# A change to a kernel

A Trainium2 kernel in raw Bass. Each change is traced through the code before it is run; then its result is given, and at the end why.

## The inputs

From the reference program:

~~~python
kernel_name = 'mk_gnn_preln_d1_gnn_r8_425aab'
_drawn_inputs = setup_inputs
def setup_inputs(seed: int=0):
    np.random.seed(seed)
    _w = jnp.asarray
    def _rec_inputs():
        import jax
        import jax.numpy as jnp
        _gk = jax.random.key(seed)
        x = -0.000202 + 1 * jax.random.normal(jax.random.fold_in(_gk, 1), (12500, 128), jnp.float32)
        _s = jax.random.randint(jax.random.fold_in(_gk, 2), (100000,), 0, 12500, jnp.int32)
        _d = jax.random.randint(jax.random.fold_in(_gk, 3), (100000,), 0, 12500, jnp.int32)
        _loop = jnp.arange(12500, dtype=jnp.int32)
        src = jnp.concatenate([_s, _d, _loop])
        dst = jnp.concatenate([_d, _s, _loop])
        _o = jnp.argsort(dst, stable=True)
        src = src[_o]
        dst = dst[_o]
        edge_attr_16 = 0.000254156 + 0.999948 * jax.random.normal(jax.random.fold_in(_gk, 11), (212500, 16), jnp.float32)
        return (x, src, dst, edge_attr_16)
    x, src, dst, edge_attr_16 = _rec_inputs()
    def _L0_gnn_setup():
        import jax, jax.numpy as jnp
        import numpy as np
        N, E = (6250, 100000)
        D, ED, L = (128, 16, 3)
        key = jax.random.key(seed)
        ks = jax.random.split(key, 16)
        inp = {'x': jax.random.normal(ks[0], (N, D), jnp.float32), 'edge_index': jax.random.randint(ks[1], (2, E), 0, N, jnp.int64), 'edge_attr': jax.random.normal(ks[2], (E, ED), jnp.float32), 'enc_w': jax.random.normal(ks[3], (D, D), jnp.float32) / np.sqrt(D), 'enc_b': jnp.zeros((D,), jnp.float32), 'edge_w': jax.random.normal(ks[4], (L, ED, D), jnp.float32) / np.sqrt(ED), 'edge_b': jnp.zeros((L, D), jnp.float32), 'mlp_w1': jax.random.normal(ks[5], (L, D, 2 * D), jnp.float32) / np.sqrt(D), 'mlp_b1': jnp.zeros((L, 2 * D), jnp.float32), 'mlp_w2': jax.random.normal(ks[6], (L, 2 * D, D), jnp.float32) / np.sqrt(2 * D), 'mlp_b2': jnp.zeros((L, D), jnp.float32), 'eps': jnp.zeros((L,), jnp.float32), 'out_w': jax.random.normal(ks[7], (D * (L + 1), D), jnp.float32) / np.sqrt(D * (L + 1)), 'out_b': jnp.zeros((D,), jnp.float32)}
        return inp
    _L0_gnn_all = _L0_gnn_setup()
    _L0_gnn_in = {k: v for k, v in _L0_gnn_all.items() if k in ('enc_w', 'enc_b', 'edge_w', 'edge_b', 'mlp_w1', 'mlp_b1', 'mlp_w2', 'mlp_b2', 'eps', 'out_w', 'out_b')}
    del _L0_gnn_all
    return {'x': x, 'src': src, 'dst': dst, 'edge_attr_16': edge_attr_16, 'L0_gnn_enc_w': _L0_gnn_in['enc_w'], 'L0_gnn_enc_b': _L0_gnn_in['enc_b'], 'L0_gnn_edge_w': _L0_gnn_in['edge_w'], 'L0_gnn_edge_b': _L0_gnn_in['edge_b'], 'L0_gnn_mlp_w1': _L0_gnn_in['mlp_w1'], 'L0_gnn_mlp_b1': _L0_gnn_in['mlp_b1'], 'L0_gnn_mlp_w2': _L0_gnn_in['mlp_w2'], 'L0_gnn_mlp_b2': _L0_gnn_in['mlp_b2'], 'L0_gnn_eps': _L0_gnn_in['eps'], 'L0_gnn_out_w': _L0_gnn_in['out_w'], 'L0_gnn_out_b': _L0_gnn_in['out_b']}
def setup_inputs(seed=0):
    import zlib
    import numpy as np
    out = dict(_drawn_inputs(seed))
    spreads = {'L0_gnn_enc_b': (0.0, 0.1),
     'L0_gnn_edge_b': (0.0, 0.1),
     'L0_gnn_mlp_b1': (0.0, 0.1),
     'L0_gnn_mlp_b2': (0.0, 0.1),
     'L0_gnn_eps': (0.0, 0.1),
     'L0_gnn_out_b': (0.0, 0.1)}
    factors = {}
    for name, (base, spread) in spreads.items():
        noise = np.random.default_rng([zlib.crc32(name.encode()), seed]).standard_normal(out[name].shape)
        drawn = base * np.exp(spread * noise) if base else spread * noise
        out[name] = jnp.asarray(drawn.astype(out[name].dtype))
    for name, factor in factors.items():
        out[name] = (out[name] * factor).astype(out[name].dtype)
    return out
~~~

## The kernel

This version passes the check below. Parts that the changes do not touch are left out, as marked.

~~~python
import concourse.bass as bass
from concourse import mybir
from contextlib import ExitStack
P = 128
D = 128
KE = 16
WIN = 64
TG = 4
EP = P
HB = 8
RING = 16
UT = 4
UC = UT * P
XP = 20
# ... lines 15 to 23 stand in the diff
               eps, out_w, out_b, out, edges, nodes):
    f32, i32 = mybir.dt.float32, mybir.dt.int32
    ALU, ACT, AX = mybir.AluOpType, mybir.ActivationFunctionType, mybir.AxisListType
    NT = x_t.shape[1] // D
    NP = NT * P
    NI = NT // UT
    ND = (-(-nodes // P) - LAST) // UT
    NU = ND + 1
    NR = ND * UT + LAST
    NTR = -(-edges // EP)
    NG = -(-NTR // TG)
    GL = NTR - (NG - 1) * TG
    NFULL = (NG - 1) // RING
    REST = NG - NFULL * RING
    NTE = src_t.shape[1]
# ... lines 39 to 45 stand in the diff
    parts = [0, FIRST] + list(range(XP, NT + 1, XP))
    NPARTS = len(parts) - 1
    assert NT % XP == 0 and FIRST % UT == 0 and FIRST < XP and XP % UT == 0 and HC == 2 and NI > 8
    assert ND * UT + LAST == -(-nodes // P) and NB == -(-NG // HB) and NGP <= P * GR and NI <= NBU
    h_table = [nc.dram_tensor(f"h_table{u}", (NR * P, D), f32).ap() for u in range(2)]
    h_units = [h[0:ND * UC, :].rearrange("(i p j) d -> p i (j d)", p=P, j=UT) for h in h_table]
    h_last = [h[ND * UC:NR * P, :].rearrange("(p j) d -> p (j d)", j=LAST) for h in h_table]
    spans_dram = nc.dram_tensor("spans", (2, NGP), i32).ap()
    ctx = ExitStack()
    with ctx:
        def sb(name, shape, dt=f32):
            return ctx.enter_context(nc.sbuf_tensor(name, shape, dt))
        def sem(name):
            return ctx.enter_context(nc.semaphore(name))
        def sems(name, n):
            return [sem(f"{name}{i}") for i in range(n)]
        out_acc = sb("out_acc", [P, NT, D])
        agg_t = sb("agg_t", [P, NP + WIN])
        rows = sb("rows", [P, RING, TG, D])
# ... lines 65 to 70 stand in the diff
        span = sb("span", [NGP // GR, GR])
        spans_i = sb("spans_i", [NGP // GR, 2, GR], i32)
        base_row = sb("base_row", [1, NGP], i32)
# ... lines 74 to 86 left out
        iota = sb("iota", [P, WIN])
        iota_far = sb("iota_far", [P, WIN])
# ... lines 89 to 91 left out
        edgew = sb("edgew", [KA, L, TG * D])
# ... lines 93 to 97 left out
        outb = sb("outb", [P, D])
# ... lines 99 to 109 left out
        hid = sb("hid", [P, HC, UC])
        h_t = sb("h_t", [P, UC])
        h_n = sb("h_n", [P, UT, D])
# ... lines 113 to 115 left out
        early = rows[:, 8:12, :, :].rearrange("p r t d -> p (r t d)")
        dst_n = early[0:NGP // GR, 0:GR * TG * EP].bitcast(i32).rearrange("c (g e) -> c g e", g=GR)
        below = early[0:1, 0:NB * ND].rearrange("a (b i) -> a b i", i=ND)
        dst_i = rows[:, 12:16, :, :].rearrange("p r t d -> p (r t d)")[0:EP, 0:NTE].bitcast(i32)
        hot_flat = onehot[:, :, :, :].rearrange("p r t w -> p (r t w)")
# ... lines 121 to 133 stand in the diff
        s_x = sems("s_x", NPARTS)
        s_dst = sem("s_dst")
        s_dst_t = sem("s_dst_t")
# ... lines 137 to 140 left out
        s_zeroed = sem("s_zeroed")
        s_step = sem("s_step")
        s_eps = sem("s_eps")
        s_ready = sem("s_ready")
# ... lines 145 to 155 left out
        edge_bias = sem("edge_bias")
# ... lines 157 to 160 left out
        o0_added = sem("o0_added")
# ... lines 162 to 168 left out
        rows_ready = sem("rows_ready")
        seeded = sem("seeded")
        o_added = sem("o_added")
        stored = sem("stored")
        p_stored = sems("p_stored", 4)
        s_w = sem("s_w")
        idx_in = sem("idx_in")
        idx_late = sem("idx_late")
# ... lines 177 to 183 stand in the diff
        f_next, f_idx, f_attr, f_rows, f_got, f_e, f_hot, f_sum, f_msg, f_agg, f_add, f_shift, f_all = (
            sem(n) for n in ("f_next", "f_idx", "f_attr", "f_rows", "f_got", "f_e", "f_hot", "f_sum", "f_msg",
                             "f_agg", "f_add", "f_shift", "f_all"))
        s_out = sem("s_out")
# ... lines 188 to 197 left out
        def wait_apart(eng, s, n):
            eng.wait_ge(s, n)
            eng.sem_inc(s_passed[eng.engine], 1)
        def part_ahead(i):
            return (i + 7) // (XP // UT) + 1, (i + 7) % (XP // UT)
        def by_act(i):
            part, u = part_ahead(i)
            return u in (1, 2, 3) if part < NPARTS else i % 2 == 1
        def wait_copied(eng, i):
            alike = sum(by_act(j) == by_act(i) for j in range(i + 1))
            eng.wait_ge(p_copied_a if by_act(i) else p_copied_v, alike)
        def load_extra(eng):
            eng.wait_ge(s_ready, 1)
            return eng.value_load(extra[0:1, 0:1], min_val=0, max_val=NP // WIN + 1)
        def far_passes(eng, n, one_pass, after=None, before=None):
            with eng.If(n > 0):
                if before:
                    before()
                with eng.Fori(0, n):
                    one_pass()
                if after:
                    after()
        def load_unit(eng, hb):
            return eng.value_load(unit_at[0:1, bass.ds(hb, 1)], min_val=0, max_val=ND)
        def unit_before(unit):
            return nc.s_assert_within(unit - 1, 0, ND - 1, skip_runtime_bounds_check_because=(
                "the table holds 1 to ND or 0, and 0 is branched around"))
        def real_tiles(body, k):
            return GL if isinstance(body, int) and k == REST - 1 else TG
        def uses_of_slot(slot):
            return NFULL + (slot < REST)
        def uses_of_half(half):
            return NFULL + (REST > half * HB)
        def load_left(eng):
            return eng.value_load(unit_at[0:1, NBU:NBU + 1], min_val=0, max_val=ND)
        def nodes_left(eng, first, node_body, before=None):
            with eng.If(first < ND):
                if before:
                    before()
                with eng.Fori(first, ND) as i:
                    node_body(i)
        def load_x(eng, part):
            t = slice(parts[part], parts[part + 1])
            eng.dma_start(out_acc[:, t, :], x_t[:, t.start * D:t.stop * D].rearrange("p (t d) -> p t d", d=D))\
               .then_inc(s_x[part], 16)
        @block.sync
        def _(sp):
            for i in range(NI):
                wait_copied(sp, i)
                made = p_rows[i % 4].rearrange("p t d -> p (t d)")
                if i < ND:
                    sp.dma_start(h_units[0][:, i, :], made).then_inc(p_stored[i % 4], 16)
                else:
                    sp.dma_start(h_last[0], made[:, 0:LAST * D]).then_inc(p_stored[i % 4], 16)
# ... lines 252 to 258 stand in the diff
                    sp.dma_start(edgew[j * KE:(j + 1) * KE, :, cols], edge_w.rearrange("l k n -> k l n"))\
                      .then_inc(s_edgew, 16)
                    sp.dma_start(edgew[KA - 1:KA, :, cols], edge_b.rearrange("(a l) n -> a l n", a=1))\
                      .then_inc(s_edgew, 16)
                if i == 14:
                    sp.dma_start(encb[:, :], enc_b).then_inc(s_par, 16)
                    sp.dma_start(encb_row, enc_b.rearrange("d a -> a d")).then_inc(s_par, 16)
                    sp.dma_start(b1s[:, :], b1).then_inc(s_par, 16)
                    sp.dma_start(b2s[:, :], b2).then_inc(s_par, 16)
                if i == 16:
# ... lines 269 to 304 stand in the diff
            g.sem_inc(stored, 16)
            g.memset(ident[:, :], 0.0).then_inc(s_const, 1)
            g.iota(iota_i[:, :], pattern=[[1, WIN]], base=0, channel_multiplier=0).then_inc(s_const, 1)
            g.iota(ends_i[:, :], pattern=[[UC, ND]], base=UC, channel_multiplier=0).then_inc(s_const, 1)
            g.iota(block_i[:, :], pattern=[[1, NB]], base=0, channel_multiplier=0).then_inc(s_const, 1)
            g.memset(eps1[:, L:L + 1], 0.0).then_inc(s_const, 1)
            g.memset(lneps[:, :], 1e-5).then_inc(s_const, 1)
            g.memset(agg_t[:, NP:NP + WIN], 0.0).then_inc(s_const, 1)
# ... lines 313 to 315 left out
            g.affine_select(out=ident[:, :], in_=ident[:, :], compare_op=ALU.not_equal, fill=1.0, base=0,
                            pattern=[[-1, P]], channel_multiplier=1).then_inc(s_const, 1)
# ... lines 318 to 323 stand in the diff
                if i >= 4:
                    g.wait_ge(p_turn, i - 3)
                for j in range(1, UT):
                    t = i * UT + j
# ... lines 328 to 335 stand in the diff
                if l:
                    g.wait_ge(stored, l * NU * 16 + 16)
                def far_pass():
# ... lines 339 to 345 stand in the diff
                for group in range(NG):
                    slot = group % RING
                    if l == 0 and group == 0:
# ... lines 349 to 363 stand in the diff
            for s in (hid_ready, h_ready):
                act.sem_inc(s, N0)
            for part in range(NPARTS):
                load_x(act, part)
                if part == 1:
# ... lines 369 to 371 left out
            def roots(part):
                t = slice(parts[part], parts[part + 1])
                act.wait_ge(s_var, part + 1)
                nc.scalar.activation(std[:, t], var[:, t], ACT.Sqrt, bias=lneps[:, 0:1], scale=1.0 / D)\
                  .then_inc(s_std, 1)
            def normalise(i):
                if i * UT in parts:
                    act.wait_ge(s_norm, parts.index(i * UT) + 1)
# ... lines 380 to 397 left out
            for i in range(NI):
                keep_turned(i)
                part, u = part_ahead(i)
# ... lines 401 to 409 left out
            for i in range(NI):
# ... lines 411 to 426 left out
                tiles = UT if i < ND else LAST
                real = slice(i * UC, i * UC + tiles * P)
                seed = dict(func=ACT.Identity, bias=encb1[:, 0:1], scale=eps1[:, 0:1])
                last = nc.scalar.activation(by_tile(agg_t[:, real], tiles),
                                            enc_ps[i % 2][:, 0:tiles * P].rearrange("d (j p) -> d j p", j=tiles),
                                            **seed)
                if real.stop < (i + 1) * UC:
                    last = nc.scalar.activation(agg_t[:, real.stop:NP], enc_ps[i % 2][:, tiles * P:UC], **seed)
                last.then_inc(seeded0, 1)
# ... lines 436 to 442 stand in the diff
                act.dma_start(w2s[:, :, :], w2[l, :, :].rearrange("(c p) n -> p c n", p=D))\
                   .then_inc(s_w, 16)
            for l in range(L):
                load_weights(l)
                def relu_z(i, cols=UC):
                    n = i + l * NU
                    for c, ps in enumerate((zh_ps, zt_ps)):
                        wait_apart(act, z_done, n * HC + (c + 1 + N0))
# ... lines 451 to 453 left out
                def relu_h(i, cols=UC):
                    n = i + l * NU
                    act.wait_ge(h_done, n + (1 + N0))
                    act.wait_ge(o_done, n + N0)
# ... lines 458 to 500 stand in the diff
            pe.sem_inc(agg_done, S0)
            for s in (z_done, h_done, tr_done, o_done):
                pe.sem_inc(s, N0)
            pe.wait_ge(s_const, N_CONST)
            def turn(i):
# ... lines 506 to 509 left out
                for j in range(UT):
                    last = nc.tensor.transpose(turn_ps[i % 2][:, j * P:(j + 1) * P], p_hn[i % 4][:, j, :], ident[:, :])
                last.then_inc(p_turn, 1)
            def h0_rows(i):
# ... lines 514 to 516 left out
                for j in range(UT):
                    cols = slice((i * UT + j) * P, (i * UT + j + 1) * P)
                    last = nc.tensor.matmul(h_ps[i % 2][:, j * D:(j + 1) * D], agg_t[:, cols], encw[:, :],
                                            start=True, stop=True)
                last.then_inc(p_h, 1)
            def h0_turned(i):
                if i >= 2:
                    pe.wait_ge(seeded0, i - 1)
                nc.tensor.matmul(enc_ps[i % 2][:, :], encw[:, :], agg_t[:, i * UC:(i + 1) * UC], start=True, stop=True)\
# ... lines 526 to 535 stand in the diff
            pe.wait_ge(s_enc, 16)
            for i in range(NI):
                if i + 1 < NI:
                    turn(i + 1)
# ... lines 540 to 558 stand in the diff
            for l in range(L):
# ... lines 560 to 569 stand in the diff
                    pe.wait_ge(o_added, n + N0)
                    nc.tensor.matmul(zh_ps[:, 0:cols], w1s[:, 0:D], moving, start=True, stop=True).then_inc(z_done, 1)
                    pe.wait_ge(rows_ready, (L - 1) * NU + N0 if l == L - 1 else n + N0)
                    nc.tensor.matmul(zt_ps[:, 0:cols], w1s[:, D:2 * D], moving, start=True, stop=True).then_inc(z_done, 1)
                def node_h(i, cols=UC):
                    n = l * NU + i
                    for c in range(HC):
                        pe.wait_ge(hid_ready, n * HC + (c + 1 + N0))
                        last = nc.tensor.matmul(zh_ps[:, 0:cols], w2s[:, c, :], hid[:, c, 0:cols], start=(c == 0),
                                                stop=(c == HC - 1))
                    last.then_inc(h_done, 1)
                def node_out(i, tiles=UT):
                    n = l * NU + i
                    cols = by_tile(h_t[:, 0:tiles * P], tiles)
                    pe.wait_ge(h_ready, n + (1 + N0))
                    if l < L - 1:
                        for j in range(tiles):
                            last = nc.tensor.transpose(zt_ps[:, j * P:(j + 1) * P], cols[:, j, :], ident[:, :])
                        last.then_inc(tr_done, 1)
                    for j in range(tiles):
                        last = nc.tensor.matmul(zh_ps[:, j * D:(j + 1) * D], cols[:, j, :], outw[:, l + 1, :],
                                                start=True, stop=True)
                    last.then_inc(o_done, 1)
                def node_body(i):
                    node_z(i)
# ... lines 595 to 635 stand in the diff
                node_z(ND, LAST * P)
                node_h(ND, LAST * P)
# ... lines 638 to 644 stand in the diff
            v = nc.vector
            step = [0]
            def own(ins):
                step[0] += 1
                ins.then_inc(s_step, 1)
                dve.wait_ge(s_step, step[0])
            dve.wait_ge(s_const, N_CONST)
            def tile_stats(part, first, n):
                if first == 0:
                    dve.wait_ge(s_x[part], 16)
                for t in range(parts[part] + first, parts[part] + first + n):
                    v.bn_stats(stats[:, t, :], out_acc[:, t, :]).then_inc(s_stats, 1)
            def variance(part):
                t = slice(parts[part], parts[part + 1])
                dve.wait_ge(s_stats, parts[part + 1])
# ... lines 660 to 731 left out
            for i in range(NI):
                if not by_act(i):
                    copy_rows(i)
                part, u = part_ahead(i)
# ... lines 736 to 749 left out
            own(v.tensor_scalar(eps1[:, :], eps1[:, :], 1.0, None, ALU.add))
            own(v.tensor_tensor(encb1[:, :], encb[:, :], eps1[:, 0:1], ALU.mult))
            dve.sem_inc(s_eps, 1)
            dve.wait_ge(s_edgew, 32 * TG)
# ... lines 754 to 771 stand in the diff
                                       numbers[0:EP, :].unsqueeze(1).broadcast_to([EP, tiles, WIN]),
                                       dst_rel[0:EP, bass.ds(g * TG, tiles)].unsqueeze(2).broadcast_to([EP, tiles, WIN]),
                                       ALU.is_equal)
            def load_base(table, g):
# ... lines 776 to 782 stand in the diff
            def far_pass():
                v.tensor_scalar(iota_far[:, :], iota_far[:, :], float(WIN), None, ALU.add).then_inc(f_shift, 1)
                v.tensor_scalar(far_row[:, :], far_row[:, :], float(WIN), float(NP), ALU.add, ALU.min)\
                 .then_inc(f_shift, 1)
# ... lines 787 to 799 stand in the diff
                v.tensor_copy(far_row[:, :], base_row[:, :]).then_inc(f_shift, 1)
# ... lines 801 to 808 stand in the diff
                dve.wait_ge(seeded, l * NU + N0)
                def node_take(i, tiles=UT):
                    n = l * NU + i
                    if l < L - 1:
                        dve.wait_ge(tr_done, n + (1 + N0))
                        dve.wait_ge(stored, n * 16 + 16)
                        v.tensor_copy(h_n[:, 0:tiles, :], zt_ps[:, 0:tiles * P].rearrange("p (t d) -> p t d", d=D))\
                         .then_inc(rows_ready, 1)
                        v.tensor_scalar(agg_t[:, bass.ds(i * UC, tiles * P)], h_t[:, 0:tiles * P],
                                        eps1[:, l + 1:l + 2], None, ALU.mult).then_inc(seeded, 1)
                    dve.wait_ge(o_done, n + (1 + N0))
# ... lines 820 to 853 stand in the diff
                node_take(ND, LAST)
def _node_order(n):
    import numpy as np
    units = (-(-n // P) - LAST) // UT
    tiles = -(-n // (P * XP)) * XP
    order = np.arange(tiles * P).reshape(tiles, P).T.copy()
    for first, count in [(i * UT, UT) for i in range(units)] + [(units * UT, LAST)]:
        order[:, first:first + count] = first * P + np.arange(P * count).reshape(P, count)
    return order
def kernel(x, src, dst, edge_attr_16, L0_gnn_enc_w, L0_gnn_enc_b, L0_gnn_edge_w, L0_gnn_edge_b, L0_gnn_mlp_w1,
# ... lines 864 to 867 left out
    x, src, dst, ea = (np.asarray(a) for a in (x, src, dst, edge_attr_16))
# ... lines 869 to 907 left out
~~~

## The check

Each version is built for the chip and then run in the instruction-level simulator with its race detector on. The run must end, and the outputs must be finite and agree with the reference within bounds. A version can fail by a data race, a semaphore race, a deadlock, NaN or inf, wrong values, a read of memory that it has not written, or a refusal by the build. The simulator fills memory that was never written with NaN and refuses most reads of bytes that still belong to an earlier tile. The race detector takes semaphore waits and drains, with what follows from them, as order. Queue order serves between TensorE's matmuls and transposes, except in the row-tile case below; on another engine it does not order a compute instruction's write after an earlier compute instruction's read, whatever the distance. It also counts as data races, when nothing orders them, two engines on one PSUM bank and 32-partition quadrant, reads included; two matmuls from different row tiles of one tiling mode into one bank and quadrant; and two Pool instructions in which different Q7 cores both read or both write the same 16 partitions, the cores being counted from each operand's start partition. A wait on an engine's compute instruction covers its earlier compute instructions. Most reads of SBUF or PSUM bytes last written under another tensor's name are refused, padding included.

## Change 1, to the kernel above

~~~diff
--- before.py
+++ after.py
@@ -15,9 +15,11 @@
 FIRST = 8
 LAST = 2
 EARLY = 64
-NE_PS = 3
+NE_PS = 4
 NA_PS = 2
-NHOT = 4
+AHEAD = 8
+BATCH = 4
+NHOT = 2 * BATCH
 S0 = 32
 N0 = 4
 def gnn_kernel(nc, x_t, src_t, dst_t, dst_g, ea_t, enc_w, enc_b, edge_w, edge_b, w1, b1, w2, b2,
@@ -39,7 +41,9 @@
     NGP = NTE // TG
     NB = NGP // HB
     NBU = NG // HB
+    NQ = NG // BATCH
     L = w1.shape[0]
+    assert REST == RING and NG % (2 * BATCH) == 0 and RING == 2 * AHEAD and AHEAD == HB == 2 * BATCH
     HC = w1.shape[2] // D
     GR = 4
     KA = TG * KE + 1
@@ -65,6 +69,7 @@
         attr = [sb(f"attr{i}", [KA, HB * EP]) for i in range(2)]
         idx = sb("idx", [P, NTE], i32)
         far_idx = sb("far_idx", [P, TG], i32)
+        far_attr = sb("far_attr", [KA, EP])
         onehot = sb("onehot", [P, NHOT, TG, WIN])
         dst_rel = sb("dst_rel", [P, NTE])
         lo = sb("lo", [NGP // GR, 2, GR])
@@ -121,13 +126,12 @@
         base_all = hot_flat[:, 0:NGP].bitcast(i32)
         stats = hot_flat[:, NGP:NGP + 6 * NT].rearrange("p (t s) -> p t s", s=6)
         bank = [ctx.enter_context(nc.psum_tensor(f"bank{i}", [P, 512], f32)) for i in range(8)]
-        e_ps = bank[0:NE_PS]
-        agg_ps = bank[NE_PS:NE_PS + NA_PS]
-        iota_ps = bank[5][:, 0:WIN]
+        e_ps = [bank[i] for i in (0, 1, 2, 5)]
+        agg_ps = bank[3:3 + NA_PS]
+        iota_ps = [ps[:, BATCH * WIN:(BATCH + 1) * WIN] for ps in agg_ps]
         zh_ps, zt_ps = bank[6], bank[7]
-        turn_ps, enc_ps, h_ps = bank[0:2], bank[2:4], bank[4:6]
-        o0_ps = [bank[i] for i in (6, 7, 0, 1)]
-        outb_ps = bank[4]
+        turn_ps, enc_ps, h_ps = bank[0:2], bank[3:5], bank[6:8]
+        o0_ps = bank[6:8]
         s_par = sem("s_par")
         s_enc = sem("s_enc")
         s_edgew = sem("s_edgew")
@@ -177,7 +181,8 @@
         attr_in = sems("attr_in", 2)
         gathered = sems("gathered", RING)
         e_done = sem("e_done")
-        summed = sem("summed")
+        placed = sem("placed")
+        hot_made = sem("hot_made")
         relued = sem("relued")
         agg_done = sem("agg_done")
         added = sem("added")
@@ -252,7 +257,7 @@
                 if i == 12:
                     sp.dma_start(idx[0:EP, 0:EARLY], src_t[:, 0:EARLY]).then_inc(idx_in, 16)
                 if i == 18:
-                    sp.wait_ge(s_zeroed, 3)
+                    sp.wait_ge(s_zeroed, 4)
                 if 0 <= i - (NI - TG - 2) < TG:
                     j = i - (NI - TG - 2)
                     cols = slice(j * D, (j + 1) * D)
@@ -269,36 +274,55 @@
                     sp.dma_start(eps1[:, 0:L], eps.partition_broadcast(P)).then_inc(s_par, 16)
                     sp.dma_start(outw[:, :, :], out_w.rearrange("(l k) n -> k l n", k=D)).then_inc(s_par, 16)
                     sp.dma_start(outb[:, :], out_b.partition_broadcast(P)).then_inc(s_par, 16)
+            def load_attr(body, half):
+                sp.dma_start(attr[half][0:KA - 1, :], ea_t[:, bass.ds((body * 2 + half) * (HB * EP), HB * EP)])\
+                  .then_inc(attr_in[half], 16)
+            load_attr(0, 0)
             sp.dma_start(dst_n, dst_g.rearrange("c (g e) -> c g e", g=GR)).then_inc(s_dst, 16)
             sp.dma_start(dst_i, dst_t).then_inc(s_dst_t, 16)
             sp.dma_start(idx[0:EP, EARLY:], src_t[:, EARLY:]).then_inc(idx_late, 16)
+            load_attr(0, 1)
+            n_far = load_extra(sp)
             for l in range(L):
                 def far_pass():
                     with sp.Fori(0, NG) as g:
                         take(sp, f_next, 1)
                         sp.dma_start(far_idx[0:EP, :], src_t[:, bass.ds(g * TG, TG)]).then_inc(f_idx, 16)
-                        sp.dma_start(attr[0][0:KA - 1, 0:EP], ea_t[:, bass.ds(g * EP, EP)]).then_inc(f_attr, 16)
-                def load_attr(body, half):
-                    sp.dma_start(attr[half][0:KA - 1, :], ea_t[:, bass.ds((body * 2 + half) * (HB * EP), HB * EP)])\
-                      .then_inc(attr_in[half], 16)
-                sp.wait_ge(e_done, l * NG + S0)
-                load_attr(0, 0)
-                load_attr(0, 1)
-                with nc.Fori(1, NFULL, engines=(mybir.EngineType.SP,), hint_back_edge=True) as c:
+                        sp.dma_start(far_attr[0:KA - 1, :], ea_t[:, bass.ds(g * EP, EP)]).then_inc(f_attr, 16)
+                def store(i):
+                    if l < L - 1:
+                        sp.wait_ge(rows_ready, i + (l * NU + 1 + N0))
+                        sp.dma_start(h_units[(l + 1) % 2][:, bass.ds(i, 1), :],
+                                     h_n[:, :, :].rearrange("p t d -> p (t d)").unsqueeze(1)).then_inc(stored, 16)
+                    else:
+                        sp.wait_ge(o_added, i + (l * NU + 1 + N0))
+                        sp.dma_start(out[:, bass.ds(i * (UT * D), UT * D)].rearrange("p (t d) -> p t d", d=D),
+                                     out_acc[:, bass.ds(i * UT, UT), :]).then_inc(s_out, 16)
+                def store_unit(hb):
+                    unit = load_unit(sp, hb)
+                    with sp.If(unit > 0):
+                        store(unit_before(unit))
+                with nc.Fori(1, NFULL + 1, engines=(mybir.EngineType.SP,), hint_back_edge=True) as c:
                     for half in range(2):
                         sp.wait_ge(e_done, c * RING + (l * NG + half * HB + S0 - HB))
                         load_attr(c, half)
-                for half in range(-(-REST // HB)):
-                    sp.wait_ge(e_done, NFULL * RING + l * NG + half * HB + S0 - HB)
-                    load_attr(NFULL, half)
-                far_passes(sp, load_extra(sp), far_pass)
-            with sp.Fori(0, ND) as i:
-                sp.wait_ge(o_added, i + ((L - 1) * NU + 1 + N0))
-                sp.dma_start(out[:, bass.ds(i * (UT * D), UT * D)].rearrange("p (t d) -> p t d", d=D),
-                             out_acc[:, bass.ds(i * UT, UT), :]).then_inc(s_out, 16)
+                        store_unit(c * 2 + (half - 2))
+                for half in range(2):
+                    if l < L - 1:
+                        sp.wait_ge(e_done, NFULL * RING + l * NG + half * HB + HB + S0)
+                        load_attr(0, half)
+                    store_unit(NFULL * 2 + half)
+                first = load_left(sp)
+                far_passes(sp, n_far, far_pass)
+                nodes_left(sp, first, store)
+                if l < L - 1:
+                    sp.wait_ge(rows_ready, ND + l * NU + (1 + N0))
+                    sp.dma_start(h_last[(l + 1) % 2], h_n[:, 0:LAST, :].rearrange("p t d -> p (t d)"))\
+                      .then_inc(stored, 16)
             sp.wait_ge(o_added, L * NU + N0)
             sp.dma_start(out[:, ND * UT * D:NR * D].rearrange("p (t d) -> p t d", d=D), out_acc[:, ND * UT:NR, :])\
               .then_inc(s_out, 16)
+            sp.wait_ge(stored, (L - 1) * NU * 16 + 16)
             sp.wait_ge(s_out, 16 * NU)
         @block.gpsimd
         def _(g):
@@ -318,6 +342,7 @@
             g.memset(edgew[:, :, :], 0.0).then_inc(s_zeroed, 1)
             for i in range(2):
                 g.memset(attr[i][:, :], 1.0).then_inc(s_zeroed, 1)
+            g.memset(far_attr[:, :], 1.0).then_inc(s_zeroed, 1)
             for i in range(NI):
                 if i * UT in parts:
                     g.wait_ge(s_norm, parts.index(i * UT) + 1)
@@ -328,8 +353,9 @@
                     last = g.tensor_scalar(p_hn[i % 4][:, j, :], out_acc[:, t, :], rstd[:, t:t + 1], nmr[:, t:t + 1],
                                            ALU.mult, ALU.add)
                 last.then_inc(p_norm_g, 1)
-            def gather(l, dst, index):
-                return g.indirect_dma_start(dst, None, h_table[l % 2], bass.IndirectOffsetOnAxis(ap=index, axis=0))
+            def gather(l, dst, index, op=ALU.bypass):
+                return g.indirect_dma_start(dst, None, h_table[l % 2], bass.IndirectOffsetOnAxis(ap=index, axis=0),
+                                            compute_op=op)
             for u in range(4):
                 g.wait_ge(p_stored[u], (NI + 3 - u) // 4 * 16)
             for l in range(L):
@@ -339,7 +365,7 @@
                     with g.Fori(0, NG):
                         take(g, f_idx, 16)
                         for j in range(TG):
-                            gather(l, rows[0:EP, 0, j, :], far_idx[0:EP, j:j + 1]).then_inc(f_rows, 16)
+                            gather(l, rows[0:EP, RING - 1, j, :], far_idx[0:EP, j:j + 1]).then_inc(f_rows, 16)
                         g.wait_ge(f_rows, 16 * TG)
                         g.inc_swdge_sem([f_rows], [16 * TG], mode="sub")
                         g.sem_inc(f_got, 1)
@@ -349,15 +375,12 @@
                         g.wait_ge(idx_in, 16)
                     if l == 0 and group == EARLY // TG:
                         g.wait_ge(idx_late, 16)
-                    if l == 0 and group == HB:
-                        g.wait_ge(s_ready, 1)
-                    if l or group >= RING:
-                        g.wait_ge(agg_done, l * NG + group + 1 + S0 - RING)
+                    g.wait_ge(placed, l * NG + group + 1 + S0)
                     tiles = min(TG, NTR - group * TG)
                     if tiles < TG:
                         g.inc_swdge_sem([gathered[slot]], [16 * (TG - tiles)], mode="add")
                     for t in range(group * TG, group * TG + tiles):
-                        gather(l, rows[0:EP, slot, t % TG, :], idx[0:EP, t:t + 1]).then_inc(gathered[slot], 16)
+                        gather(l, rows[0:EP, slot, t % TG, :], idx[0:EP, t:t + 1], ALU.add).then_inc(gathered[slot], 16)
                 far_passes(g, load_extra(g), far_pass)
         @block.scalar
         def _(act):
@@ -436,7 +459,8 @@
             def far_pass():
                 with act.Fori(0, NG):
                     take(act, f_sum, 1)
-                    nc.scalar.activation(rows[0:EP, 0, :, :], rows[0:EP, 0, :, :], ACT.Relu).then_inc(f_msg, 1)
+                    nc.scalar.activation(rows[0:EP, RING - 1, :, :], rows[0:EP, RING - 1, :, :], ACT.Relu)\
+                      .then_inc(f_msg, 1)
             n_far = load_extra(act)
             def load_weights(l):
                 act.dma_start(w1s[:, :], w1[l, :, :]).then_inc(s_w, 16)
@@ -458,43 +482,28 @@
                     wait_apart(act, seeded, (L - 1) * NU + N0 if l == L - 1 else n + N0)
                     nc.scalar.activation(h_t[:, 0:cols], zh_ps[:, 0:cols], ACT.Relu, bias=b2s[:, l:l + 1])\
                       .then_inc(h_ready, 1)
-                def store(i):
-                    n = i + l * NU
-                    act.wait_ge(rows_ready, n + (1 + N0))
-                    act.dma_start(h_units[(l + 1) % 2][:, bass.ds(i, 1), :],
-                                  h_n[:, :, :].rearrange("p t d -> p (t d)").unsqueeze(1)).then_inc(stored, 16)
-                def store_last():
-                    act.wait_ge(rows_ready, ND + l * NU + (1 + N0))
-                    act.dma_start(h_last[(l + 1) % 2], h_n[:, 0:LAST, :].rearrange("p t d -> p (t d)"))\
-                       .then_inc(stored, 16)
                 def node_body(i):
                     relu_z(i)
                     relu_h(i)
-                    if l < L - 1:
-                        store(i)
-                def edge_body(b, groups):
-                    for k in range(groups):
+                def edge_body(b):
+                    for k in range(RING):
                         half, kk = k // HB, k % HB
-                        if kk == 0 and groups - k >= HB:
+                        if kk == 0:
                             unit = load_unit(act, b * 2 + half)
-                        tiles = real_tiles(b, k)
-                        act.wait_ge(summed, b * RING + (l * NG + k + 1 + S0))
-                        part = rows[0:EP, k, 0:tiles, :]
+                        act.wait_ge(gathered[k], (b + (l * uses_of_slot(k) + 1)) * (16 * TG))
+                        part = rows[0:EP, k, 0:real_tiles(b, k), :]
                         nc.scalar.activation(part, part, ACT.Relu).then_inc(relued, 1)
-                        if kk in (2, 3, 5)[:3 if l < L - 1 else 2] and groups - half * HB >= HB:
+                        if kk in (3, 5):
                             with act.If(unit > 0):
-                                (relu_z if kk == 2 else relu_h if kk == 3 else store)(unit_before(unit))
+                                (relu_z if kk == 3 else relu_h)(unit_before(unit))
                 with nc.Fori(0, NFULL, engines=(mybir.EngineType.Activation,), hint_back_edge=True) as b:
-                    edge_body(b, RING)
-                edge_body(NFULL, REST)
+                    edge_body(b)
+                edge_body(NFULL)
                 first = load_left(act)
                 far_passes(act, n_far, far_pass)
                 nodes_left(act, first, node_body)
                 relu_z(ND, LAST * P)
                 relu_h(ND, LAST * P)
-                if l < L - 1:
-                    store_last()
-            act.wait_ge(stored, (L - 1) * NU * 16 + 16)
         @block.tensor
         def _(pe):
             pe.sem_inc(e_done, S0)
@@ -526,10 +535,10 @@
                   .then_inc(h0_enc, 1)
             def o0(i):
                 pe.wait_ge(h0_ready, i + 1)
-                if i >= 4:
-                    pe.wait_ge(o0_added, i - 3)
+                if i >= 2:
+                    pe.wait_ge(o0_added, i - 1)
                 for j in range(UT):
-                    last = nc.tensor.matmul(o0_ps[i % 4][:, j * D:(j + 1) * D], hid[:, i % 2, j * P:(j + 1) * P],
+                    last = nc.tensor.matmul(o0_ps[i % 2][:, j * D:(j + 1) * D], hid[:, i % 2, j * P:(j + 1) * P],
                                             outw[:, 0, :], start=True, stop=True)
                 last.then_inc(o0_done, 1)
             turn(0)
@@ -540,19 +549,30 @@
                 h0_rows(i)
             pe.wait_ge(p_kept, NI)
             pe.wait_ge(s_par, 16 * N_PAR)
+            def edge_terms(dst, cols, l, tiles=TG):
+                return nc.tensor.matmul(dst[0:EP, 0:tiles * D], cols, edgew[:, l, 0:tiles * D], start=True, stop=True)
+            def e_terms(l, b, k):
+                half, kk = k // HB, k % HB
+                if kk == 0:
+                    wait_apart(pe, attr_in[half], (b + (l * uses_of_half(half) + 1)) * 16)
+                pe.wait_ge(placed, b * RING + (l * NG + k + 1 - NE_PS + S0))
+                edge_terms(e_ps[k % NE_PS], attr[half][:, kk * EP:(kk + 1) * EP], l, real_tiles(b, k))\
+                    .then_inc(e_done, 1)
             h0_turned(0)
+            pe.wait_ge(edge_bias, 1)
+            wait_copied(pe, NI - 2)
+            wait_copied(pe, NI - 1)
             for i in range(NI):
                 if i + 1 < NI:
                     h0_turned(i + 1)
                 o0(i)
+                if i < AHEAD:
+                    e_terms(0, 0, i)
             pe.wait_ge(seeded0, NI)
             pe.wait_ge(o0_added, NI)
-            pe.wait_ge(edge_bias, 1)
-            def edge_terms(dst, cols, l, tiles=TG):
-                return nc.tensor.matmul(dst[0:EP, 0:tiles * D], cols, edgew[:, l, 0:tiles * D], start=True, stop=True)
             def window_sums(dst, slot, hot_slot, tiles=TG):
                 for j in range(tiles):
-                    last = nc.tensor.matmul(dst[:, 0:WIN], rows[0:EP, slot, j, :], onehot[0:EP, hot_slot, j, :],
+                    last = nc.tensor.matmul(dst, rows[0:EP, slot, j, :], onehot[0:EP, hot_slot, j, :],
                                             start=(j == 0), stop=(j == tiles - 1))
                 return last
             n_far = load_extra(pe)
@@ -560,10 +580,10 @@
                 def far_pass():
                     with pe.Fori(0, NG):
                         take(pe, f_attr, 16)
-                        edge_terms(e_ps[0], attr[0][:, 0:EP], l).then_inc(f_e, 1)
+                        edge_terms(e_ps[0], far_attr[:, :], l).then_inc(f_e, 1)
                         take(pe, f_hot, 1)
                         take(pe, f_msg, 1)
-                        window_sums(agg_ps[0], 0, 0).then_inc(f_agg, 1)
+                        window_sums(agg_ps[0][:, 0:WIN], RING - 1, NHOT - 1).then_inc(f_agg, 1)
                 def node_z(i, cols=UC):
                     n = l * NU + i
                     moving = agg_t[:, bass.ds(i * UC, cols)]
@@ -595,41 +615,41 @@
                     node_h(i)
                     node_out(i)
                 pe.wait_ge(s_w, l * 32 + 32)
-                def edge_body(b, groups):
-                    first_group = b * RING + l * NG
-                    def e_terms(k):
+                def sums(b, k):
+                    batch, i = k // BATCH, k % BATCH
+                    if i == 0:
+                        pe.wait_ge(hot_made, b * (RING // BATCH) + (l * NQ + batch + 1 + S0))
+                    pe.wait_ge(relued, b * RING + (l * NG + k + 1))
+                    last = window_sums(agg_ps[batch % NA_PS][:, i * WIN:(i + 1) * WIN], k, k % NHOT, real_tiles(b, k))
+                    if i == BATCH - 1:
+                        last.then_inc(agg_done, 1)
+                def edge_body(b):
+                    for k in range(RING):
                         half, kk = k // HB, k % HB
                         if kk == 0:
-                            wait_apart(pe, attr_in[half], (b + (l * uses_of_half(half) + 1)) * 16)
-                        edge_terms(e_ps[k % NE_PS], attr[half][:, kk * EP:(kk + 1) * EP], l, real_tiles(b, k))\
-                            .then_inc(e_done, 1)
-                    def sums(k):
-                        pe.wait_ge(relued, first_group + (k + 1))
-                        window_sums(agg_ps[k % NA_PS], k, k % NHOT, real_tiles(b, k)).then_inc(agg_done, 1)
-                    for k in range(min(2, groups)):
-                        e_terms(k)
-                    for k in range(groups):
-                        half, kk = k // HB, k % HB
-                        if kk == 0 and groups - k >= HB:
                             unit = load_unit(pe, b * 2 + half)
-                        if k + 2 < groups:
-                            e_terms(k + 2)
-                        sums(k)
-                        if kk in (1, 2, 3) and groups - half * HB >= HB:
+                        if k < AHEAD:
+                            e_terms(l, b, k + AHEAD)
+                        elif not isinstance(b, int):
+                            e_terms(l, b + 1, k - AHEAD)
+                        elif l < L - 1:
+                            e_terms(l + 1, 0, k - AHEAD)
+                        sums(b, k)
+                        if kk in (2, 4, 6):
                             with pe.If(unit > 0):
-                                if kk == 1:
-                                    wait_apart(pe, added, first_group + (half * HB + S0))
+                                if kk == 2:
+                                    wait_apart(pe, added, b * RING + (l * NG + half * HB + S0))
                                     node_z(unit_before(unit))
-                                elif kk == 2:
+                                elif kk == 4:
                                     node_h(unit_before(unit))
                                 else:
                                     node_out(unit_before(unit))
                 def all_added():
                     wait_apart(pe, added, l * NG + (NG + S0))
                 with nc.Fori(0, NFULL, engines=(mybir.EngineType.PE,), hint_back_edge=True) as b:
-                    edge_body(b, RING)
+                    edge_body(b)
                 first = load_left(pe)
-                edge_body(NFULL, REST)
+                edge_body(NFULL)
                 far_passes(pe, n_far, far_pass, lambda: take(pe, f_all, 1), all_added)
                 nodes_left(pe, first, node_body, all_added)
                 all_added()
@@ -638,7 +658,8 @@
                 node_out(ND, LAST)
         @block.vector
         def _(dve):
-            dve.sem_inc(summed, S0)
+            dve.sem_inc(placed, S0)
+            dve.sem_inc(hot_made, S0)
             dve.sem_inc(added, S0)
             for s in (seeded, rows_ready, o_added):
                 dve.sem_inc(s, N0)
@@ -754,18 +775,26 @@
             first_bias = edgew[KA - 1:KA, 0, :].rearrange("k (t d) -> k t d", d=D)
             v.tensor_tensor(first_bias, first_bias, encb_row.unsqueeze(1).broadcast_to([1, TG, D]), ALU.add)\
              .then_inc(edge_bias, 1)
-            own(v.tensor_copy(outb_ps.rearrange("p (t d) -> p t d", d=D),
-                              outb[:, :].unsqueeze(1).broadcast_to([P, UT, D])))
+            def place(l, b, k):
+                tiles = real_tiles(b, k)
+                dve.wait_ge(e_done, b * RING + (l * NG + k + 1 + S0))
+                v.tensor_copy(rows[0:EP, k, 0:tiles, :],
+                              e_ps[k % NE_PS][0:EP, 0:tiles * D].rearrange("p (t d) -> p t d", d=D)).then_inc(placed, 1)
             for i in range(NI):
                 if i == 6:
                     find_units()
                 dve.wait_ge(o0_done, i + 1)
                 acc = out_acc[:, i * UT:(i + 1) * UT, :]
-                v.tensor_tensor(acc, o0_ps[i % 4][:, :].rearrange("p (t d) -> p t d", d=D), acc, ALU.add)\
+                v.tensor_tensor(acc, o0_ps[i % 2][:, :].rearrange("p (t d) -> p t d", d=D), acc, ALU.add)\
                  .then_inc(o0_added, 1)
                 dve.wait_ge(o0_added, i + 1)
-                v.tensor_tensor(acc, outb_ps.rearrange("p (t d) -> p t d", d=D), acc, ALU.add)\
+                v.tensor_tensor(acc, outb[:, :].unsqueeze(1).broadcast_to([P, UT, D]), acc, ALU.add)\
                  .then_inc(outb_added, 1)
+                if i == UT:
+                    for u in range(4):
+                        dve.wait_ge(p_stored[u], (NI + 3 - u) // 4 * 16)
+                if i < AHEAD:
+                    place(0, 0, i)
             dve.wait_ge(outb_added, NI)
             def one_hot(slot, numbers, g, tiles=TG):
                 return v.tensor_tensor(onehot[0:EP, slot, 0:tiles, :],
@@ -776,7 +805,7 @@
                 return dve.value_load(table[0:1, bass.ds(g, 1)], min_val=0, max_val=NP)
             def add_window(base, ps):
                 cols = agg_t[:, bass.ds(base, WIN)]
-                return v.tensor_tensor(cols, ps[:, 0:WIN], cols, ALU.add)
+                return v.tensor_tensor(cols, ps, cols, ALU.add)
             def add_terms(slot, ps, tiles=TG):
                 part = rows[0:EP, slot, 0:tiles, :]
                 return v.tensor_tensor(part, ps[0:EP, 0:tiles * D].rearrange("p (t d) -> p t d", d=D), part, ALU.add)
@@ -787,13 +816,13 @@
                 take(dve, f_shift, 2)
                 with dve.Fori(0, NG) as g:
                     dve.sem_inc(f_next, 1)
-                    one_hot(0, iota_far[:, :], g).then_inc(f_hot, 1)
+                    one_hot(NHOT - 1, iota_far[:, :], g).then_inc(f_hot, 1)
                     take(dve, f_e, 1)
                     take(dve, f_got, 1)
-                    add_terms(0, e_ps[0]).then_inc(f_sum, 1)
+                    add_terms(RING - 1, e_ps[0]).then_inc(f_sum, 1)
                     base = load_base(far_row, g)
                     take(dve, f_agg, 1)
-                    add_window(base, agg_ps[0]).then_inc(f_add, 1)
+                    add_window(base, agg_ps[0][:, 0:WIN]).then_inc(f_add, 1)
                     take(dve, f_add, 1)
             def windows_back():
                 v.tensor_copy(iota_far[:, :], iota[:, :]).then_inc(f_shift, 1)
@@ -801,8 +830,9 @@
                 take(dve, f_shift, 2)
                 dve.sem_inc(f_all, 1)
             dve.wait_ge(o0_added, NI)
-            own(v.tensor_copy(iota_ps, iota[:, :]))
             dve.wait_ge(seeded0, NI)
+            for ps in iota_ps:
+                own(v.tensor_copy(ps, iota[:, :]))
             n_far = load_extra(dve)
             bases = [dve.alloc_register(f"base{k}") for k in range(RING)]
             for l in range(L):
@@ -820,34 +850,75 @@
                     acc = out_acc[:, bass.ds(i * UT, tiles), :]
                     v.tensor_tensor(acc, zh_ps[:, 0:tiles * P].rearrange("p (t d) -> p t d", d=D), acc, ALU.add)\
                      .then_inc(o_added, 1)
-                def edge_body(b, groups):
-                    first_group = b * RING + l * NG
-                    def accumulate(k):
+                def one_hots(b, batch):
+                    for k in range(batch * BATCH, (batch + 1) * BATCH):
+                        last = one_hot(k % NHOT, iota_ps[batch % NA_PS], b * RING + k, real_tiles(b, k))
+                    last.then_inc(hot_made, 1)
+                def first_places(at, b, batch):
+                    for k in range(batch * BATCH, batch * BATCH + BATCH // 2):
+                        place(at, b, k)
+                def last_places(at, b, batch):
+                    for k in range(batch * BATCH + BATCH // 2, (batch + 1) * BATCH):
+                        place(at, b, k)
+                def accumulate(b, batch):
+                    dve.wait_ge(agg_done, b * (RING // BATCH) + (l * NQ + batch + 1 + S0))
+                    for k in range(batch * BATCH, (batch + 1) * BATCH):
                         base = dve.snap(bases[k], min_val=0, max_val=NP)
-                        dve.wait_ge(agg_done, first_group + (k + 1 + S0))
-                        dve.wait_ge(added, first_group + (k + S0))
-                        add_window(base, agg_ps[k % NA_PS]).then_inc(added, 1)
-                    for k in range(groups):
-                        half, kk = k // HB, k % HB
-                        if kk == 0:
-                            if groups - k >= HB:
-                                unit = load_unit(dve, b * 2 + half)
-                            dve.load(bases[half * HB:(half + 1) * HB], base_row[0:1, bass.ds(b * RING + half * HB, HB)])
-                        tiles = real_tiles(b, k)
-                        one_hot(k % NHOT, iota_ps, b * RING + k, tiles)
-                        if k >= 2:
-                            accumulate(k - 2)
-                        dve.wait_ge(e_done, first_group + (k + 1 + S0))
-                        dve.wait_ge(gathered[k], (b + (l * uses_of_slot(k) + 1)) * (16 * TG))
-                        add_terms(k, e_ps[k % NE_PS], tiles).then_inc(summed, 1)
-                        if kk == 4 and groups - half * HB >= HB:
-                            with dve.If(unit > 0):
-                                node_take(unit_before(unit))
-                    for k in range(max(groups - 2, 0), groups):
-                        accumulate(k)
+                        dve.wait_ge(added, b * RING + (l * NG + k + S0))
+                        i = k % BATCH
+                        add_window(base, agg_ps[batch % NA_PS][:, i * WIN:(i + 1) * WIN]).then_inc(added, 1)
+                def load_bases(b, half):
+                    dve.load(bases[half * HB:(half + 1) * HB], base_row[0:1, bass.ds(b * RING + half * HB, HB)])
+                def take_unit(hb):
+                    unit = load_unit(dve, hb)
+                    with dve.If(unit > 0):
+                        node_take(unit_before(unit))
+                if l == 0:
+                    one_hots(0, 0)
+                first_places(l, 0, 2)
+                last_places(l, 0, 2)
+                one_hots(0, 1)
                 with nc.Fori(0, NFULL, engines=(mybir.EngineType.DVE,), hint_back_edge=True) as b:
-                    edge_body(b, RING)
-                edge_body(NFULL, REST)
+                    load_bases(b, 0)
+                    first_places(l, b, 3)
+                    accumulate(b, 0)
+                    one_hots(b, 2)
+                    last_places(l, b, 3)
+                    take_unit(b * 2)
+                    first_places(l, b + 1, 0)
+                    accumulate(b, 1)
+                    one_hots(b, 3)
+                    last_places(l, b + 1, 0)
+                    load_bases(b, 1)
+                    first_places(l, b + 1, 1)
+                    accumulate(b, 2)
+                    one_hots(b + 1, 0)
+                    last_places(l, b + 1, 1)
+                    take_unit(b * 2 + 1)
+                    first_places(l, b + 1, 2)
+                    accumulate(b, 3)
+                    one_hots(b + 1, 1)
+                    last_places(l, b + 1, 2)
+                load_bases(NFULL, 0)
+                load_bases(NFULL, 1)
+                first_places(l, NFULL, 3)
+                accumulate(NFULL, 0)
+                one_hots(NFULL, 2)
+                last_places(l, NFULL, 3)
+                take_unit(NFULL * 2)
+                if l < L - 1:
+                    first_places(l + 1, 0, 0)
+                accumulate(NFULL, 1)
+                one_hots(NFULL, 3)
+                if l < L - 1:
+                    last_places(l + 1, 0, 0)
+                    first_places(l + 1, 0, 1)
+                accumulate(NFULL, 2)
+                if l < L - 1:
+                    one_hots(0, 0)
+                    last_places(l + 1, 0, 1)
+                take_unit(NFULL * 2 + 1)
+                accumulate(NFULL, 3)
                 first = load_left(dve)
                 far_passes(dve, n_far, far_pass, windows_back, lambda: dve.wait_ge(added, l * NG + (NG + S0)))
                 nodes_left(dve, first, node_take)
~~~

### Trace

1. The hunks in order.
   - Constants: NE_PS=4, AHEAD=8, BATCH=4, NHOT=8. New NQ and asserts.
   - `far_attr` is new, and `onehot` doubles.
   - Banks: `e_ps` 0,1,2,5; `agg_ps` 3,4; `iota_ps` columns 256:320 of banks 3,4; `turn_ps` 0,1; `enc_ps` 3,4; `h_ps` and `o0_ps` 6,7.
   - Semaphores: `summed` becomes `placed` and `hot_made`.
   - SP: attr prefetch across layers, and the `stored` DMAs moved here.
   - Pool: gathers accumulate and wait on `placed`; far gathers use slot 15.
   - ACT: waits on `gathered`, no stores.
   - PE: edge terms eight groups ahead, window sums in batches of four.
   - DVE: `place`, batched one-hots and accumulates, `outb` from SBUF.

2. Constants. 212500 edges give NTR=1661, NG=416, GL=1, NFULL=25, REST=16, NQ=104, NI=25, ND=24, NU=25. `REST == RING`, `NG % 8 == 0` and `RING == 2*AHEAD` all hold. Space grows by 4096+512 B. The large printed tensors (51200+51456+32768+8192+6656+8192+6656+6144 B, plus about 20 KiB of small ones) stay near 190 KB of about 208 KiB, so the growth fits.

3. Does `place` overwrite a slot still in use? It waits only on `e_done`. Slot 0 of body b+1: PE issues `e_terms(l, b + 1, 0)` at k=8, after `sums(b,0)`. Matmuls complete in order, so `e_done` covers that read. `sums` had waited on `relued`, and ACT on `gathered`. Slot 8 of body b is issued at k=0, after `sums(b-1,8)`. Across layers, k=8..15 of body 25 issues layer l+1's groups 0..7. Ordered throughout.

4. Accumulating gather. The skill page on DMA says accumulate is allowed on the GpSimd path only, and that it reads its destination and writes later. The destination was written by `place`, and `g.wait_ge(placed, l * NG + group + 1 + S0)` precedes the gather. The next write of that slot is behind step 3's chain. The last group has one tile: place, gather, ReLU, one-hot and sums all use GL=1, and `inc_swdge_sem` adds 48. Destination elements are distinct; a source row may repeat.

5. Rows aliases in the prologue. `early` and `dst_i` occupy slots 8..15. The removed `s_ready` wait guarded them; now group 8 waits for `placed`, and DVE's first place of slot 8 follows `dve.wait_ge(outb_added, NI)`, which covers the reads of `find_units`. Slots 0..7: the definitions of `p_hn` and `p_rows` are left out. Transposes of `p_hn` precede `e_terms` on PE, and all `p_stored` counts are awaited before place 4. This fits `p_rows` in slots 4..7, but the printed lines do not show it.

6. Prologue banks. Could o0 in bank 6 meet a late reader of `h_ps`? `wait_copied(pe, 23)` counts all ACT copies and `wait_copied(pe, 24)` all DVE copies (23 is odd, 24 even, both past the last part). `o0(i)` waits `o0_added >= i-1`, which frees bank i%2. Edge terms into banks 0,1 follow `p_kept` NI; banks 2 and 5 have no other printed user. `e_terms` k waits `placed >= k-3+S0`, so group 4 waits for place 0. Closed.

7. Can DVE read iota in bank 3 while PE writes sums there? `one_hots(b,2)` comes after `accumulate(b,0)`, which waited for batch 0's `agg_done`. PE is then in batch 1, bank 4, and batch 2 waits `hot_made`. `one_hots(b,3)` reads bank 4 after accumulate 1, while PE is limited to bank 3. `one_hots(b+1,0)` follows accumulate 2, and `one_hots(b+1,1)` follows accumulate 3. At a layer start the same spacing holds. The same `hot_made` wait protects the accumulate reads.

8. Does `start=True` destroy iota or a neighbouring window? The skill page on PSUM says it clears bits, not data, over the bank. Groups 0..3 of a batch run one after another in disjoint 64-column ranges, each finished before the next starts. Iota is written after `seeded0` NI, when ACT has left `enc_ps`. Values survive.

9. DVE and PE for deadlock, layer 0. DVE's places 8..11 need PE positions 0..3; `sums(0)` needs `hot_made` of batch 0, made earlier. Position 4 needs batch 1, made after place 11. Places 12..15 need positions 4..7. At position 6 `node_out` needs ACT's `relu_h`, which follows group 5's ReLU and `node_h` at 4. Then `take_unit`; positions 8,9 need batch 2, already made.

10. Turn of a body. DVE does `first_places(l, b+1, 2)` (positions 0,1 of b+1) before `accumulate(b,3)`. PE's `node_z` at position 2 waits for `added`: DVE needs only position 1, so it moves. Place 11 at position 3 comes after `node_z`, whose `o_added` was met by the previous take. At position 10 `added >= 16b+8` is met by accumulate 1, which precedes place 2 of the next body. No cycle.

11. SP. c=1: attr half 0 waits 8 terms, half 1 waits 16; each matches the last reader of that buffer. c runs to 25, then next-layer loads wait 408 and 416. `attr_in` reaches 26 per layer, as `uses_of_half` gives. `store_unit(c*2-2)` blocks until body c-1's first take; the next half's attr is needed only at body c's position 0, and its own wait needs position 7 of body c-1. The second take waits for `stored` of the first, issued already. Last units 50 and 51 follow. No cycle.

12. Stores. `h_n` is rewritten only after `stored` n*16+16. Gpsimd's initial 16 is awaited before the first take, so SP's increments come later. Table l%2 is read while the other is written. Final `stored` and `s_out` (25 stores) are both awaited.

13. One-hot and register counts. Each layer makes 104 batches, with layer l+1's batch 0 made in layer l's tail; PE waits `l * NQ + batch + 1 + S0`. Bases 0..7 and 8..15 are loaded before their accumulates. `real_tiles` with b+1 sees only k<12, so GL is missed nowhere.

14. Far passes. Slot 15, onehot 7, `far_attr`, `e_ps[0]` and `agg_ps[0]` hold nothing prefetched: next-layer places use slots 0..7, one-hots 0..3, and all eight PSUM terms are already copied. `added` at NG covers them. `s_zeroed` totals 1+2+1=4.

15. Remaining: DVE `acc` after `o0_added` is awaited, and `outb` is in SBUF, with its load wait in unprinted lines near the eps work. The riskiest new access is DVE reading iota in the banks of the sums, closed by the `hot_made` wait after the matching accumulate. What stays uncertain is the unseen aliases and the builder's handling of an accumulating gather. The forecast is a pass.

Verdict before the run: it passes the check (chance of passing: 82 in 100).

### Result

The version passed the check. It also gave the right result on a Trainium2 chip.

## Why change 1 passed

A near version deadlocked:

~~~text
DeadlockException: Deadlock detected!
simulate(): machine quiescent with 6 timeline(s) still parked — deadlock:
  Core 0: PE waits for DVE, DVE waits for PE.
  The program has branches, so an instruction said to be still to come may never run.
  Core 0: PE is stuck at I-19289 (EventSemaphore, just before kernel.py:591): added (Sem177) is 52 and must be >= 56. DVE I-21597 (TensorTensor, kernel.py:808) adds 1 on each pass of its loop, and DVE is stuck in that loop at I-21734; 95 more instructions would add to it.
[cut]
~~~

From that version to this one:

~~~diff
--- before.py
+++ after.py
@@ -855,6 +855,9 @@
                         last = one_hot(k % NHOT, iota_ps[batch % NA_PS], b * RING + k, real_tiles(b, k))
                     last.then_inc(hot_made, 1)
-                def places(at, b, batch):
-                    for k in range(batch * BATCH, (batch + 1) * BATCH):
+                def first_places(at, b, batch):
+                    for k in range(batch * BATCH, batch * BATCH + BATCH // 2):
+                        place(at, b, k)
+                def last_places(at, b, batch):
+                    for k in range(batch * BATCH + BATCH // 2, (batch + 1) * BATCH):
                         place(at, b, k)
                 def accumulate(b, batch):
@@ -873,38 +876,46 @@
                 if l == 0:
                     one_hots(0, 0)
-                places(l, 0, 2)
+                first_places(l, 0, 2)
+                last_places(l, 0, 2)
                 one_hots(0, 1)
                 with nc.Fori(0, NFULL, engines=(mybir.EngineType.DVE,), hint_back_edge=True) as b:
                     load_bases(b, 0)
-                    places(l, b, 3)
+                    first_places(l, b, 3)
                     accumulate(b, 0)
                     one_hots(b, 2)
+                    last_places(l, b, 3)
                     take_unit(b * 2)
-                    places(l, b + 1, 0)
+                    first_places(l, b + 1, 0)
                     accumulate(b, 1)
                     one_hots(b, 3)
+                    last_places(l, b + 1, 0)
                     load_bases(b, 1)
-                    places(l, b + 1, 1)
+                    first_places(l, b + 1, 1)
                     accumulate(b, 2)
                     one_hots(b + 1, 0)
+                    last_places(l, b + 1, 1)
                     take_unit(b * 2 + 1)
-                    places(l, b + 1, 2)
+                    first_places(l, b + 1, 2)
                     accumulate(b, 3)
                     one_hots(b + 1, 1)
+                    last_places(l, b + 1, 2)
                 load_bases(NFULL, 0)
                 load_bases(NFULL, 1)
-                places(l, NFULL, 3)
+                first_places(l, NFULL, 3)
                 accumulate(NFULL, 0)
                 one_hots(NFULL, 2)
+                last_places(l, NFULL, 3)
                 take_unit(NFULL * 2)
                 if l < L - 1:
-                    places(l + 1, 0, 0)
+                    first_places(l + 1, 0, 0)
                 accumulate(NFULL, 1)
                 one_hots(NFULL, 3)
                 if l < L - 1:
-                    places(l + 1, 0, 1)
+                    last_places(l + 1, 0, 0)
+                    first_places(l + 1, 0, 1)
                 accumulate(NFULL, 2)
                 if l < L - 1:
                     one_hots(0, 0)
+                    last_places(l + 1, 0, 1)
                 take_unit(NFULL * 2 + 1)
                 accumulate(NFULL, 3)
~~~

The tightest place is the order of DVE's places and accumulates. `place(l, b + 1, k)` for k = 0..3 waits for edge terms that PE issues at positions 8, 9, 10 and 11 of body b. At position 10 PE also waits in `wait_apart(pe, added, b * RING + (l * NG + half * HB + S0))`, which needs `accumulate(b, 1)`.

This version runs `first_places(l, b + 1, 0)` (positions 8 and 9), then `accumulate(b, 1)`, and only later `last_places(l, b + 1, 0)`. At the next body's position 2, `first_places(l, b + 1, 2)` before `accumulate(b, 3)` needs positions 0 and 1 only.

The near version ran all four in `places(l, b + 1, 0)` first. Place 3 needed position 11, behind PE's wait at position 10. Its message fits: in layer 0, 56 = 16 + 8 + 32 is body 1, second half, and 52 = 32 + 16 + 4 means `accumulate(1, 0)` was done and `accumulate(1, 1)` was not. The message names PE, DVE and `added`; that DVE stood at place 3 is likely, not printed. Body 0 probably passed because its unit entry was 0.

The deciding rule comes from the code: both engines run in program order, and neither may wait for something the other issues behind its own wait for work that the first has yet to issue.

The trace in hindsight. Step 10 decided it: it sets `first_places(l, b+1, 2)` against the wait at position 2, and for position 10 notes that accumulate 1 "precedes place 2 of the next body". The near version lacks that order.

Recounted: NTR 1661, NG 416, GL 1, attribute waits 408 and 416, 104 batches per layer, `s_zeroed` 4.

Step 2's "about 20 KiB of small ones", step 5's placing of `p_rows` and the cover for `find_units`, and step 15's `outb` load wait rest on left-out lines. The result settles that the space fits, the build accepts the accumulating gather, and the aliases pass the check; the chip run gave correct values as well.

To carry over. When one engine's copies are moved ahead of its accumulates, list for each copy the other engine's loop position that issues its producer, and check that none lies behind a wait for the accumulate that follows.
